# A change to a kernel

A Trainium2 kernel in raw Bass. Each change is traced through the code before it is run; then its result is given, and at the end why.

## The inputs

From the reference program:

~~~python
kernel_name = 'mk_decoder_preln_d1_seqx_r4_2e1123'
~~~

The reference program's inputs, by name, type and shape:

~~~text
x: float32 [32, 112, 256]
ctx_1024: float32 [32, 375, 256]
mask_BxSxS2_ik1: int32 [32, 112, 375]
L0_attn_norm1_w: float32 [256]
L0_attn_Wq: float32 [256, 256]
L0_attn_Wk: float32 [256, 256]
L0_attn_Wv: float32 [256, 256]
L0_attn_beta_w: float32 [256, 1]
L0_attn_beta_b: float32 [1]
L0_attn_Wo: float32 [256, 256]
L0_attn_alpha_logit: float32 [256]
L0_attn_norm2_w: float32 [256]
L0_attn_w_gate: float32 [256, 512]
L0_attn_w_up: float32 [256, 512]
L0_attn_w_down: float32 [512, 256]
L0_xattn_wq: float32 [256, 256]
L0_xattn_wk: float32 [256, 256]
L0_xattn_wv: float32 [256, 256]
L0_xattn_w_out: float32 [256, 256]
L0_ffn_gate_w: float32 [6, 256]
L0_ffn_gate_b: float32 [6]
L0_ffn_ew1: float32 [6, 256, 256]
L0_ffn_ew2: float32 [6, 256, 256]
L0_ffn_ew3: float32 [6, 256, 256]
L0_ffn_fc1: float32 [256, 256]
L0_ffn_fc2: float32 [256, 256]
L0_ffn_fc3: float32 [256, 256]
~~~

## The kernel

This version passes the check below. Parts that the changes do not touch are left out, as marked.

~~~python
from contextlib import ExitStack
import numpy as np
import concourse.bass as bass
from concourse import mybir
ALU = mybir.AluOpType
ACT = mybir.ActivationFunctionType
F32 = mybir.dt.float32
F32R = mybir.dt.float32r
BF16 = mybir.dt.bfloat16
I32 = mybir.dt.int32
AX = mybir.AxisListType.X
P = 128
B, T, D = 32, 112, 256
S2 = 375
HEADS, HD = 16, 16
FF = 512
NE, EW = 6, 256
GB = 4
G = B // GB
GT = GB * T
DC = D // P
FC = FF // P
KC = 3
KP = S2 // KC
S2E = S2 + 1
LEVELS = (2, 4, 8, 16, 32, 64)
BIG = float(2 ** 40)
ROWS = 3 * HD
HPB = 4
LN_EPS, RMS_EPS = 1e-5, 1e-6
M_SLNEG, M_SUNEG, M_LE, M_B1, M_BT = 0, 1, 2, 3, 4
N_MASKS = 5 + len(LEVELS)
# ... lines 33 to 47 left out
def decoder_layer(nc, io, out):
    with ExitStack() as ctx:
        def sb_in(scope):
            return lambda name, shape, dt=F32: scope.enter_context(nc.sbuf_tensor(name, shape, dt))
        def sem(name):
            return ctx.enter_context(nc.semaphore(name))
        sb = sb_in(ctx)
        bank = [ctx.enter_context(nc.psum_tensor(f"bank{i}", [P, 512], F32)) for i in range(8)]
        x = sb("x_res", [T, B, D])
        ident = sb("ident_sb", [P, P])
        pcol = sb("pcol", [P, 4, DC])
# ... lines 59 to 62 left out
        xwq = sb("xwq_sb", [P, DC, D])
        xwk = sb("xwk_sb", [P, DC, D])
# ... lines 65 to 70 left out
        stats = sb("stats", [T, GB, 6])
        mv = sb("mv", [T, GB, 2])
        rs = sb("rs", [T, 2, GB])
# ... lines 74 to 134 left out
        with ExitStack() as scope:
# ... lines 136 to 145 left out
            hid3 = w3("hid3", [P, 2, DC, GT])
        apart = {nc.gpsimd.engine: sem("pool_waited"), nc.vector.engine: sem("dve_waited")}
        names = """x_in w_in1 w_in2 w_in3 c_in setup_pool setup_dve setup_act alpha_t alpha_d
            stat1 var1 rs1 xn1 h1 ht_ps1 ht_act1 ht_dve1 q_ps k_ps v_ps q_sb va_sb v_scan tanh_b ksq kscale_a kscale_b kscale_c kscale
            kt_sb kT_ps vt_ps kT_sb vt_sb gram_ps aq_ps negs cmask tri0a tri0 aT_sb
            xps xsb tps_t tps_tt tri_up triT_up y_ps y_sb oT_ps oT_a oT_d wo_ps x1_sb x1_sq rms_a rms x_plus h2_sb h2t_ps h2t_a h2t_d
            g_ps u_ps silu hid_sb down_ps x_mlp""".split()
        s = {n: sem(n) for n in names}
        s2 = {n: sem("c_" + n) for n in """ctx0 ctx1 ready flags stat rs h hT_ps hT_sb q_ps q_hi q_lo k_ps k_hi k_lo v_ps v_sb qst0 qst1 kst0 kst1
            max_ps smax mt_ps negm negm_in sc_ps exp pv_done pv_ps pv_sb ot_ps rden on onT_ps onT_sb wo_ps x_new""".split()}
        s3 = {n: sem("e_" + n) for n in """stat rs h ht_ps ht_a ht_d lg_ps logit ex den prob cmp rank sel wsum gate g_ps u_ps silu hid d_ps x_new x_out""".split()}
        block = ctx.enter_context(nc.Block())
        def cols(j, width=T):
            return slice(j * width, (j + 1) * width)
        def over_rows(mask):
            return masks[:, mask, :].unsqueeze(1).broadcast_to([T, GB, T])
        def wait_apart(eng, semaphore, value):
            eng.wait_ge(semaphore, value)
            eng.sem_inc(apart[eng.engine], 1)
        def loaded(pair):
            return pair * 48 + 48
        def stacked(pair):
            return pair * 96 + 96
        @block.sync
        def _(sp):
            for g in range(G):
                sp.dma_start(x[:, g * GB:(g + 1) * GB, :], io["x"][g * GB:(g + 1) * GB].rearrange("b t d -> t b d")).then_inc(s["x_in"], 16)
            for tile, name in ((wq, "L0_attn_Wq"), (wk, "L0_attn_Wk"), (wv, "L0_attn_Wv"), (wo, "L0_attn_Wo"),
                               (wgate, "L0_attn_w_gate"), (wup, "L0_attn_w_up"), (wdown, "L0_attn_w_down")):
                sp.dma_start(tile[:], io[name].rearrange("(c p) n -> p c n", p=P)).then_inc(s["w_in1"], 16)
            sp.dma_start(wbeta[:], io["L0_attn_beta_w"]).then_inc(s["w_in1"], 16)
            for tile, name in ((xwq, "xwq"), (xwk, "xwk"), (xwv, "xwv"), (xwo, "xwo")):
# ... lines 178 to 183 left out
            def load_context(pair, par):
                b = pair * 2 + par
                ready = s2["ctx0"] if par == 0 else s2["ctx1"]
                sp.dma_start(ctxT[:, par], io["ctxT"][bass.ds(b, 1)].rearrange("a (c p) k -> p (a c) k", p=P)).then_inc(ready, 16)
                sp.dma_start(maskq[:, par, :], io["mask"][bass.ds(b, 1)].rearrange("a q k -> (a q) k")).then_inc(ready, 16)
                sp.dma_start(maskk[:, par], io["maskT"][bass.ds(b, 1)].rearrange("a (c p) q -> p (a c) q", p=KP)).then_inc(ready, 16)
            def spread_heads(pair, par):
                b = pair * 2 + par
                for tile, src, r, ready, done, n in ((qst, qhi, 0, "q_hi", "qst", T), (qst, qhi, 1, "q_hi", "qst", T), (qst, qlo, 2, "q_lo", "qst", T),
                                                  (kst, khi, 0, "k_hi", "kst", S2), (kst, klo, 1, "k_lo", "kst", S2), (kst, khi, 2, "k_hi", "kst", S2)):
                    sp.wait_ge(s2[ready], b + 1)
                    for m in range(DC):
                        dst = tile[par][r * HD:(r + 1) * HD, cols(m, HEADS // DC), 0:n]
                        sp.dma_start(dst.bitcast(F32), src[:, m].bitcast(F32)).then_inc(s2[f"{done}{par}"], 16)
            def spread_max(pair, par):
                b = pair * 2 + par
                sp.wait_ge(s2["negm"], b + 1)
                sp.dma_start(qst[par][ROWS:ROWS + 1].bitcast(F32), negm[:].bitcast(F32)).then_inc(s2["negm_in"], 16)
            load_context(0, 0)
            load_context(0, 1)
            sp.wait_ge(s2["ready"], 1)
            spread_heads(0, 0)
            with sp.Fori(0, B // 2 - 1) as pair:
                b = pair * 2
                for par in range(2):
                    spread_max(pair, par)
                    spread_heads(pair + par, 1 - par)
                    sp.wait_ge(s2["v_ps"], b + par + 1)
                    sp.wait_ge(s2["flags"], b + par + 1)
                    load_context(pair + 1, par)
            spread_max(B // 2 - 1, 0)
            spread_heads(B // 2 - 1, 1)
            spread_max(B // 2 - 1, 1)
            with sp.Fori(0, G) as g:
                sp.wait_ge(s3["x_new"], (g + 1) * (NE + 1))
                sp.dma_start(out[bass.ds(g * GB, GB)].rearrange("b t d -> t b d"), x[:, bass.ds(g * GB, GB), :]).then_inc(s3["x_out"], 16)
            sp.wait_ge(s3["x_out"], 16 * G)
        @block.gpsimd
        def _(pool):
            pool.dma_start(ident[:], io["ident"]).then_inc(s["c_in"], 16)
            pool.dma_start(masks[:], io["masks"]).then_inc(s["c_in"], 16)
            pool.dma_start(keep[:], io["keep"]).then_inc(s["c_in"], 16)
            for n, name in enumerate(("L0_attn_norm1_w", "L0_attn_norm2_w", "L0_attn_alpha_logit")):
                pool.dma_start(pcol[:, n, :], io[name]).then_inc(s["c_in"], 16)
            pool.dma_start(betab[:, 0:1], io["L0_attn_beta_b"].partition_broadcast(T)).then_inc(s["c_in"], 16)
            pool.dma_start(gateb[:], io["L0_ffn_gate_b"].partition_broadcast(T)).then_inc(s["c_in"], 16)
            nc.gpsimd.memset(half[:, 0, :], -0.5)
            nc.gpsimd.memset(half[:, 1, :], 0.5).then_inc(s["setup_pool"], 1)
            pool.wait_ge(s["setup_pool"], 1)
            with pool.Fori(0, G) as g:
                pool.wait_ge(s["var1"], g + 1)
# ... lines 235 to 249 left out
                nc.gpsimd.tensor_scalar(small[:, 5], small[:, 5], 1.0 / D, RMS_EPS, ALU.mult, ALU.add).then_inc(s["rms_a"], 1)
                pool.wait_ge(s["rms_a"], g + 1)
                nc.gpsimd.tensor_tensor(small[:, 5], small[:, 5], half[:, 0, :], op=ALU.pow).then_inc(s["rms"], 1)
                nc.gpsimd.tensor_tensor(x[:, bass.ds(g * GB, GB), :], x[:, bass.ds(g * GB, GB), :], x1[:], op=ALU.add).then_inc(s["x_plus"], 1)
            pool.wait_ge(s["x_mlp"], G)
            for i in range(2):
                nc.gpsimd.memset(kst[i][:].bitcast(F32), 1.0)
                nc.gpsimd.memset(vaug[i][:], 1.0)
            nc.gpsimd.tensor_scalar(negbig[:], ident[0:KP, 0:KP], -BIG, None, ALU.mult).then_inc(s2["ready"], 1)
            def mask_bias(pair, par):
                b = pair * 2 + par
                ready = s2["ctx0"] if par == 0 else s2["ctx1"]
                wait_apart(pool, ready, loaded(pair))
                nc.gpsimd.tensor_scalar(biasq[:, par, :], maskq[:, par, :], 1.0, -BIG, ALU.is_equal, ALU.mult)
                nc.gpsimd.tensor_scalar(flagk[:, par], maskk[:, par], 1.0, None, ALU.is_equal).then_inc(s2["flags"], 1)
            def rsqrt(b):
                pool.wait_ge(s2["stat"], b + 1)
                nc.gpsimd.tensor_tensor(rs[:, 0, 0:1], rs[:, 0, 0:1], half[:, 0, 0:1], op=ALU.pow).then_inc(s2["rs"], 1)
            rsqrt(0)
            mask_bias(0, 0)
            with pool.Fori(0, B // 2 - 1) as pair:
                b = pair * 2
                for par in range(2):
                    pool.wait_ge(s2["smax"], HEADS * (b + par) + 1)
                    mask_bias(pair + par, 1 - par)
                    rsqrt(b + par + 1)
            pool.wait_ge(s2["smax"], HEADS * (B - 2) + 1)
            mask_bias(B // 2 - 1, 1)
            rsqrt(B - 1)
            with pool.Fori(0, G) as g:
                pool.wait_ge(s3["stat"], g + 1)
                nc.gpsimd.tensor_tensor(rs[:, 0, :], rs[:, 0, :], half[:, 0, :], op=ALU.pow).then_inc(s3["rs"], 1)
        @block.tensor
        def _(pe):
            def transpose_in(src, b0, b1, done, last=True):
                for c in range(DC):
                    for j in range(GB):
                        mm = pe.transpose(bank[b0 if c == 0 else b1][:, cols(j)], src[:, j, cols(c, P)], ident[0:T, 0:T])
                mm.then_inc(done, 1)
# ... lines 289 to 386 left out
                mm.then_inc(s["down_ps"], 1)
            pe.wait_ge(s["w_in2"], 16 * 4)
            pe.nop().then_inc(s2["pv_done"], 2)
            def project(pair, par):
                b = pair * 2 + par
                ready = s2["ctx0"] if par == 0 else s2["ctx1"]
                pe.wait_ge(ready, loaded(pair))
                if not (isinstance(b, int) and b == 0):
                    pe.wait_ge(s2["smax"], b * HEADS)
                for m in range(DC):
                    for c in range(DC):
                        mm = pe.matmul(bank[4 + m][:, 0:S2], xwk[:, c, cols(m, P)], ctxT[:, par, c], start=c == 0, stop=c == DC - 1)
                mm.then_inc(s2["k_ps"], 1)
                pe.wait_ge(s2["h"], b + 1)
                for c in range(DC):
                    mm = pe.transpose(bank[7][:, cols(c)], h2[:, cols(c, P)], ident[0:T, 0:T])
                mm.then_inc(s2["hT_ps"], 1)
                pe.wait_ge(s2["hT_sb"], b + 1)
                for m in range(DC):
                    for c in range(DC):
                        mm = pe.matmul(bank[7][:, 2 * T + m * T:2 * T + (m + 1) * T], xwq[:, c, cols(m, P)], h2T[:, c], start=c == 0, stop=c == DC - 1)
                mm.then_inc(s2["q_ps"], 1)
                pe.wait_ge(s2["k_lo"], b + 1)
                for c3 in range(KC):
                    for c in range(DC):
                        mm = pe.matmul(bank[4 + c3 // 2][0:KP, cols(c3 % 2, D)], ctxT[:, par, c, cols(c3, KP)], xwv[:, c], start=c == 0, stop=c == DC - 1)
                mm.then_inc(s2["v_ps"], 1)
            def row_max(pair, par):
                b = pair * 2 + par
                pe.wait_ge(s2[f"qst{par}"], stacked(pair))
                pe.wait_ge(s2[f"kst{par}"], stacked(pair))
                pe.wait_ge(s2["v_sb"], b + 1)
                for hd in range(HEADS):
                    if hd >= 2:
                        pe.wait_ge(s2["smax"], HEADS * b + hd - 1)
                    pe.matmul(bank[4 + hd % 2][0:T, 0:S2E], qst[par][0:ROWS, hd], kst[par][0:ROWS, hd], start=True, stop=True).then_inc(s2["max_ps"], 1)
                pe.wait_ge(s2["smax"], HEADS * (b + 1))
                pe.wait_ge(s2["q_lo"], b + 1)
                pe.transpose(bank[7][0:HEADS, 0:T], smax[:], ident[0:T, 0:T]).then_inc(s2["mt_ps"], 1)
            def scores(pair, par, n):
                b = pair * 2 + par
                c3, hf = n // 2, n % 2
                if n == 0:
                    pe.wait_ge(s2["negm_in"], 16 * (b + 1))
                    pe.wait_ge(s2["flags"], b + 1)
                pe.wait_ge(s2["exp"], 6 * b + n + 1)
                for u in range(2):
                    bk = bank[2 * (n % 2) + u]
                    pe.matmul(bk[0:KP, 0:GT], negbig[:], flagk[:, par, c3, :].unsqueeze(1).broadcast_to([KP, HPB, T]), start=True, stop=False, skip_group_check=True)
                    for i in range(HPB):
                        hd = 8 * hf + HPB * u + i
                        mm = pe.matmul(bk[0:KP, cols(i)], kst[par][:, hd, cols(c3, KP)], qst[par][:, hd], start=False, stop=True, skip_group_check=True)
                mm.then_inc(s2["sc_ps"], 1)
            def weighted_values(pair, par, n):
                b = pair * 2 + par
                c3, hf = n // 2, n % 2
                pe.wait_ge(s2["exp"], 6 * b + n + 3)
                for i in range(2 * HPB):
                    hd = 8 * hf + i
                    row = 2 * HD * (hd % HPB)
                    mm = pe.matmul(bank[6][row:row + 2 * HD, cols(hd // HPB)], vaug[par][:, c3, hd], pr[n % 2][:, i],
                                   start=(c3 == 0 and hd < HPB), stop=(c3 == KC - 1), skip_group_check=True)
                mm.then_inc(s2["pv_done"], 1)
            def close_row(pair, par):
                b = pair * 2 + par
                pe.wait_ge(s2["pv_sb"], b + 1)
                for g4 in range(HPB):
                    mm = pe.transpose(bank[7][0:T, cols(g4, P)], pv[:, cols(g4)], ident[:])
                mm.then_inc(s2["ot_ps"], 1)
                pe.wait_ge(s2["on"], b + 1)
                for c in range(DC):
                    mm = pe.transpose(bank[7][:, cols(c)], on[:].rearrange("q h d -> q (h d)")[:, cols(c, P)], ident[0:T, 0:T])
                mm.then_inc(s2["onT_ps"], 1)
                pe.wait_ge(s2["onT_sb"], b + 1)
                for c in range(DC):
                    mm = pe.matmul(bank[7][0:T, 0:D], onT[:, c], xwo[:, c], start=c == 0, stop=c == DC - 1)
                mm.then_inc(s2["wo_ps"], 1)
            def attend(pair, par):
                b = pair * 2 + par
                row_max(pair, par)
                scores(pair, par, 0)
                for n in range(1, 6):
                    scores(pair, par, n)
                    weighted_values(pair, par, n - 1)
                weighted_values(pair, par, 5)
                close_row(pair, par)
            project(0, 0)
            with pe.Fori(0, B // 2 - 1) as pair:
                b = pair * 2
                for par in range(2):
                    attend(pair, par)
                    pe.wait_ge(s2["x_new"], b + par + 1)
                    project(pair + par, 1 - par)
            attend(B // 2 - 1, 0)
            pe.wait_ge(s2["x_new"], B - 1)
            project(B // 2 - 1, 1)
            attend(B // 2 - 1, 1)
            pe.wait_ge(s["w_in3"], 16 * (3 * (NE + 1) + 1))
            with pe.Fori(0, G) as g:
                pe.wait_ge(s3["h"], g + 1)
# ... lines 487 to 506 left out
                def contract(e):
                    pe.wait_ge(s3["hid"], DC * (NE + 1) * g + DC * (e + 1))
                    if e == 0:
                        pe.wait_ge(s3["logit"], g + 1)
                    if e >= 2:
                        pe.wait_ge(s3["x_new"], (NE + 1) * g + e - 1)
                    for j in range(GB):
                        for c in range(DC):
                            mm = pe.matmul(bank[2 * (e % 2) + j // 2][0:T, cols(j % 2, D)], hid3[:, e % 2, c, cols(j)], e2[:, e, c], start=c == 0, stop=c == DC - 1)
                    mm.then_inc(s3["d_ps"], 1)
# ... lines 517 to 522 left out
        def _(act):
# ... lines 524 to 528 left out
            with act.Fori(0, G) as g:
# ... lines 530 to 565 left out
                act.wait_ge(s["oT_ps"], g + 1)
                nc.scalar.copy(oT[:, 0], bank[6][:, 0:GT]).then_inc(s["oT_a"], 1)
                act.wait_ge(s["x1_sb"], g + 1)
                for j in range(GB):
                    last = nc.scalar.activation(kt[:, j], x1[:, j], ACT.Square, accum_out=small[:, 5, j:j + 1])
                last.then_inc(s["x1_sq"], 1)
                act.wait_ge(s["h2t_ps"], g + 1)
                nc.scalar.copy(hT[:, 0], bank[2][:, 0:GT]).then_inc(s["h2t_a"], 1)
                for m in range(FC):
                    act.wait_ge(s["g_ps"], FC * g + m + 1)
                    if m >= 2:
                        act.wait_ge(s["hid_sb"], FC * g + m - 1)
                    nc.scalar.activation(sg[:, m % 2], bank[4 + m % 2][:, 0:GT], ACT.Silu).then_inc(s["silu"], 1)
            def split_projections(pair, par):
                b = pair * 2 + par
                act.wait_ge(s2["k_ps"], b + 1)
                if not (isinstance(b, int) and b == 0):
                    act.wait_ge(s2[f"kst{1 - par}"], stacked(pair - 1 + par))
                    act.wait_ge(s2[f"qst{1 - par}"], stacked(pair - 1 + par))
                for m in range(DC):
                    last = nc.scalar.copy(khi[:, m], bank[4 + m][:, 0:S2])
                last.then_inc(s2["k_hi"], 1)
                act.wait_ge(s2["hT_ps"], b + 1)
                nc.scalar.copy(h2T[:], bank[7][:, 0:2 * T]).then_inc(s2["hT_sb"], 1)
                act.wait_ge(s2["q_ps"], b + 1)
                nc.scalar.copy(qhi[:], bank[7][:, 2 * T:4 * T]).then_inc(s2["q_hi"], 1)
                act.wait_ge(s2["v_ps"], b + 1)
                for c3 in range(KC):
                    last = nc.scalar.copy(vaug[par][:, c3, :, 0:HD], bank[4 + c3 // 2][0:KP, cols(c3 % 2, D)].rearrange("k (h d) -> k h d", d=HD))
                last.then_inc(s2["v_sb"], 1)
            def softmax_row(pair, par):
                b = pair * 2 + par
                act.wait_ge(s2["mt_ps"], b + 1)
                nc.scalar.mul(negm[:], bank[7][0:HEADS, 0:T], -1.0).then_inc(s2["negm"], 1)
                for n in range(6):
                    act.wait_ge(s2["sc_ps"], 6 * b + n + 1)
                    act.wait_ge(s2["pv_done"], 6 * b + n + 1)
                    for u in range(2):
                        last = nc.scalar.activation(pr[n % 2][:, HPB * u:HPB * (u + 1)], bank[2 * (n % 2) + u][0:KP, 0:GT], ACT.Exp, scale=1.0 / HD ** 0.5)
                    last.then_inc(s2["exp"], 1)
                act.wait_ge(s2["pv_done"], 6 * b + 8)
                nc.scalar.copy(pv[:], bank[6][:, 0:GT]).then_inc(s2["pv_sb"], 1)
                act.wait_ge(s2["onT_ps"], b + 1)
                nc.scalar.copy(onT[:], bank[7][:, 0:2 * T]).then_inc(s2["onT_sb"], 1)
            act.wait_ge(s2["ready"], 1)
            act.nop().then_inc(s2["exp"], 2)
            act.wait_ge(s["x_mlp"], G)
            split_projections(0, 0)
            with act.Fori(0, B // 2 - 1) as pair:
                b = pair * 2
                for par in range(2):
                    softmax_row(pair, par)
                    split_projections(pair + par, 1 - par)
            softmax_row(B // 2 - 1, 0)
            split_projections(B // 2 - 1, 1)
            softmax_row(B // 2 - 1, 1)
            with act.Fori(0, G) as g:
                act.wait_ge(s3["ht_ps"], g + 1)
                nc.scalar.copy(h3T[:, 0], bank[0][:, 0:GT]).then_inc(s3["ht_a"], 1)
                act.wait_ge(s3["logit"], g + 1)
                nc.scalar.activation(prob[:], logit[:], ACT.Exp, scale=-1.0).then_inc(s3["ex"], 1)
                for it in range(DC * (NE + 1)):
                    act.wait_ge(s3["g_ps"], DC * (NE + 1) * g + it + 1)
# ... lines 629 to 632 left out
        def _(dve):
# ... lines 634 to 650 left out
            def group_stats(g, done):
                for j in range(GB):
                    nc.vector.bn_stats(out=stats[:, j], in_=x[:, bass.ds(g * GB + j, 1), :].rearrange("t a d -> t (a d)")).then_inc(done, 1)
                wait_apart(dve, done, (GB + 1) * g + GB)
                for j in range(GB):
                    last = nc.vector.bn_aggr(out=mv[:, j], in_=stats[:, j])
                last.then_inc(done, 1)
                dve.wait_ge(done, (GB + 1) * (g + 1))
            with dve.Fori(0, G) as g:
# ... lines 660 to 691 left out
                NL = len(LEVELS)
# ... lines 693 to 729 left out
                dve.wait_ge(s["x_mlp"], g + 1)
            def x_row(b):
                return x[:, bass.ds(b, 1), :].rearrange("t a d -> t (a d)")
            def normalise(b):
                nc.vector.bn_stats(out=stats[:, 0], in_=x_row(b)).then_inc(s2["rden"], 1)
                wait_apart(dve, s2["rden"], 4 * b + 1)
                nc.vector.bn_aggr(out=mv[:, 0], in_=stats[:, 0]).then_inc(s2["rden"], 1)
                dve.wait_ge(s2["rden"], 4 * b + 2)
                nc.vector.tensor_scalar(rs[:, 0, 0:1], mv[:, 0, 1:2], LN_EPS, None, ALU.add).then_inc(s2["stat"], 1)
                dve.wait_ge(s2["rs"], b + 1)
                nc.vector.tensor_scalar(h2[:], x_row(b), mv[:, 0, 0:1], rs[:, 0, 0:1], ALU.subtract, ALU.mult).then_inc(s2["h"], 1)
            def split_projections_low(pair, par):
                b = pair * 2 + par
                dve.wait_ge(s2["k_hi"], b + 1)
                for m in range(DC):
                    last = nc.vector.tensor_tensor(klo[:, m], bank[4 + m][:, 0:S2], khi[:, m].bitcast(F32), op=ALU.subtract)
                last.then_inc(s2["k_lo"], 1)
                dve.wait_ge(s2["q_hi"], b + 1)
                nc.vector.tensor_tensor(qlo[:], bank[7][:, 2 * T:4 * T].rearrange("p (m q) -> p m q", m=DC), qhi[:].bitcast(F32), op=ALU.subtract).then_inc(s2["q_lo"], 1)
            def maxima(pair, par):
                b = pair * 2 + par
                dve.wait_ge(s2["flags"], b + 1)
                for hd in range(HEADS):
                    if hd >= 2:
                        dve.wait_ge(s2["smax"], HEADS * b + hd - 1)
                    wait_apart(dve, s2["max_ps"], HEADS * b + hd + 1)
                    nc.vector.tensor_tensor_reduce(out=junk[:, hd % 2, :], in0=bank[4 + hd % 2][0:T, 0:S2], in1=biasq[:, par, :], scale=1.0, scalar=-3e38,
                                                   op0=ALU.add, op1=ALU.max, accum_out=smax[:, hd:hd + 1]).then_inc(s2["smax"], 1)
            def finish_row(b):
                dve.wait_ge(s2["ot_ps"], b + 1)
                o = bank[7][0:T, :].rearrange("q (h d) -> q h d", h=HEADS)
                nc.vector.reciprocal(rden[:], o[:, :, HD:HD + 1]).then_inc(s2["rden"], 1)
                dve.wait_ge(s2["rden"], 4 * b + 3)
                nc.vector.tensor_tensor(on[:], o[:, :, 0:HD], rden[:].broadcast_to([T, HEADS, HD]), op=ALU.mult).then_inc(s2["on"], 1)
                dve.wait_ge(s2["wo_ps"], b + 1)
                nc.vector.tensor_tensor(x_row(b), x_row(b), bank[7][0:T, 0:D], op=ALU.add).then_inc(s2["x_new"], 1)
                nc.vector.memset(junk[:, 0, 0:1], 0.0).then_inc(s2["rden"], 1)
                dve.wait_ge(s2["rden"], 4 * b + 4)
            normalise(0)
            split_projections_low(0, 0)
            with dve.Fori(0, B // 2 - 1) as pair:
                b = pair * 2
                for par in range(2):
                    maxima(pair, par)
                    finish_row(b + par)
                    normalise(b + par + 1)
                    split_projections_low(pair + par, 1 - par)
            maxima(B // 2 - 1, 0)
            finish_row(B - 2)
            normalise(B - 1)
            split_projections_low(B // 2 - 1, 1)
            maxima(B // 2 - 1, 1)
            finish_row(B - 1)
            dve.wait_ge(s2["x_new"], B)
            with dve.Fori(0, G) as g:
                for j in range(GB):
                    nc.vector.bn_stats(out=stats[:, j], in_=x[:, bass.ds(g * GB + j, 1), :].rearrange("t a d -> t (a d)"))
                nc.vector.memset(junk[:, 0, 0:1], 0.0).then_inc(s3["den"], 1)
                wait_apart(dve, s3["den"], 3 * g + 1)
                for j in range(GB):
                    last = nc.vector.bn_aggr(out=mv[:, j], in_=stats[:, j])
                last.then_inc(s3["den"], 1)
                dve.wait_ge(s3["den"], 3 * g + 2)
                nc.vector.tensor_scalar(rs[:, 0, :], mv[:, :, 1], LN_EPS, None, ALU.add).then_inc(s3["stat"], 1)
                dve.wait_ge(s3["rs"], g + 1)
                for j in range(GB):
                    row = x[:, bass.ds(g * GB + j, 1), :].rearrange("t a d -> t (a d)")
# ... lines 797 to 826 left out
                def hidden(e):
                    for m in range(DC):
                        it = DC * e + m
                        dve.wait_ge(s3["silu"], DC * (NE + 1) * g + it + 1)
                        dve.wait_ge(s3["u_ps"], DC * (NE + 1) * g + it + 1)
                        if e >= 2 and m == 0:
                            dve.wait_ge(s3["d_ps"], (NE + 1) * g + e - 1)
                        nc.vector.tensor_tensor(hid3[:, e % 2, m], sg3[:, it % 2], bank[6 + it % 2][:, 0:GT], op=ALU.mult).then_inc(s3["hid"], 1)
                def accumulate(e):
                    dve.wait_ge(s3["d_ps"], (NE + 1) * g + e + 1)
                    if e > 0:
                        dve.wait_ge(s3["x_new"], (NE + 1) * g + e)
                    for j in range(GB):
                        row = x[:, bass.ds(g * GB + j, 1), :].rearrange("t a d -> t (a d)")
                        part = bank[2 * (e % 2) + j // 2][0:T, cols(j % 2, D)]
                        if e < NE:
                            last = nc.vector.scalar_tensor_tensor(out=row, in0=part, scalar=gate[:, j, e:e + 1], in1=row, op0=ALU.mult, op1=ALU.add)
                        else:
                            last = nc.vector.tensor_tensor(row, row, part, op=ALU.add)
                    last.then_inc(s3["x_new"], 1)
# ... lines 847 to 853 left out
def kernel(**inputs):
# ... lines 855 to 858 left out
    def split_heads(w):
        return np.ascontiguousarray(w.T.reshape(D, *heads_last).transpose(0, 1, 3, 2).reshape(D, D))
# ... lines 861 to 878 left out
    io = {n: nc.dram_tensor(f"in_{n}", a.shape, mybir.dt.from_np(a.dtype), kind="ExternalInput").ap() for n, a in arrays.items()}
    out = nc.dram_tensor("out", (B, T, D), F32, kind="ExternalOutput").ap()
# ... lines 881 to 884 left out
~~~

## The check

Each version is built for the chip and then run in the instruction-level simulator with its race detector on. The run must end, and the outputs must be finite and agree with the reference within bounds. A version can fail by a data race, a semaphore race, a deadlock, NaN or inf, wrong values, a read of memory that it has not written, or a refusal by the build. The simulator fills memory that was never written with NaN and refuses most reads of bytes that still belong to an earlier tile.

## Change 1, to the kernel above

~~~diff
--- before.py
+++ after.py
@@ -52,7 +52,8 @@
         def sem(name):
             return ctx.enter_context(nc.semaphore(name))
         sb = sb_in(ctx)
-        bank = [ctx.enter_context(nc.psum_tensor(f"bank{i}", [P, 512], F32)) for i in range(8)]
+        psum = ctx.enter_context(nc.psum_tensor("psum", [P, 8, 512], F32))
+        bank = [psum[:, i, :] for i in range(8)]
         x = sb("x_res", [T, B, D])
         ident = sb("ident_sb", [P, P])
         pcol = sb("pcol", [P, 4, DC])
@@ -151,7 +152,7 @@
             xps xsb tps_t tps_tt tri_up triT_up y_ps y_sb oT_ps oT_a oT_d wo_ps x1_sb x1_sq rms_a rms x_plus h2_sb h2t_ps h2t_a h2t_d
             g_ps u_ps silu hid_sb down_ps x_mlp""".split()
         s = {n: sem(n) for n in names}
-        s2 = {n: sem("c_" + n) for n in """ctx0 ctx1 ready flags stat rs h hT_ps hT_sb q_ps q_hi q_lo k_ps k_hi k_lo v_ps v_sb qst0 qst1 kst0 kst1
+        s2 = {n: sem("c_" + n) for n in """ctx0 ctx1 ready bn flags stat rs h hT_ps hT_sb q_ps q_hi q_lo k_ps k_hi k_lo v_ps v_sb qst0 qst1 kst0 kst1
             max_ps smax mt_ps negm negm_in sc_ps exp pv_done pv_ps pv_sb ot_ps rden on onT_ps onT_sb wo_ps x_new""".split()}
         s3 = {n: sem("e_" + n) for n in """stat rs h ht_ps ht_a ht_d lg_ps logit ex den prob cmp rank sel wsum gate g_ps u_ps silu hid d_ps x_new x_out""".split()}
         block = ctx.enter_context(nc.Block())
@@ -203,17 +204,28 @@
             load_context(0, 1)
             sp.wait_ge(s2["ready"], 1)
             spread_heads(0, 0)
-            with sp.Fori(0, B // 2 - 1) as pair:
-                b = pair * 2
+            def load_ahead(pair, par):
+                b = pair * 2 + par
+                sp.wait_ge(s2["v_ps"], b + 2)
+                sp.wait_ge(s2["flags"], b + 2)
+                load_context(pair + 1 + par, 1 - par)
+            sp.wait_ge(s2["v_ps"], 1)
+            sp.wait_ge(s2["flags"], 1)
+            load_context(1, 0)
+            spread_heads(0, 1)
+            spread_max(0, 0)
+            with sp.Fori(0, B // 2 - 2) as pair:
                 for par in range(2):
-                    spread_max(pair, par)
-                    spread_heads(pair + par, 1 - par)
-                    sp.wait_ge(s2["v_ps"], b + par + 1)
-                    sp.wait_ge(s2["flags"], b + par + 1)
-                    load_context(pair + 1, par)
-            spread_max(B // 2 - 1, 0)
-            spread_heads(B // 2 - 1, 1)
-            spread_max(B // 2 - 1, 1)
+                    load_ahead(pair, par)
+                    spread_max(pair + par, 1 - par)
+                    spread_heads(pair + 1, par)
+            last = B // 2 - 1
+            load_ahead(last - 1, 0)
+            spread_max(last - 1, 1)
+            spread_heads(last, 0)
+            spread_max(last, 0)
+            spread_heads(last, 1)
+            spread_max(last, 1)
             with sp.Fori(0, G) as g:
                 sp.wait_ge(s3["x_new"], (g + 1) * (NE + 1))
                 sp.dma_start(out[bass.ds(g * GB, GB)].rearrange("b t d -> t b d"), x[:, bass.ds(g * GB, GB), :]).then_inc(s3["x_out"], 16)
@@ -265,17 +277,19 @@
             def rsqrt(b):
                 pool.wait_ge(s2["stat"], b + 1)
                 nc.gpsimd.tensor_tensor(rs[:, 0, 0:1], rs[:, 0, 0:1], half[:, 0, 0:1], op=ALU.pow).then_inc(s2["rs"], 1)
-            rsqrt(0)
-            mask_bias(0, 0)
-            with pool.Fori(0, B // 2 - 1) as pair:
-                b = pair * 2
+            for par in range(2):
+                mask_bias(0, par)
+                rsqrt(par)
+            def two_ahead(pair, par):
+                b = pair * 2 + par
+                rsqrt(b + 2)
+                pool.wait_ge(s2["sc_ps"], 6 * (b + 1))
+                mask_bias(pair + 1, par)
+            with pool.Fori(0, B // 2 - 2) as pair:
                 for par in range(2):
-                    pool.wait_ge(s2["smax"], HEADS * (b + par) + 1)
-                    mask_bias(pair + par, 1 - par)
-                    rsqrt(b + par + 1)
-            pool.wait_ge(s2["smax"], HEADS * (B - 2) + 1)
-            mask_bias(B // 2 - 1, 1)
-            rsqrt(B - 1)
+                    two_ahead(pair, par)
+            for par in range(2):
+                two_ahead(B // 2 - 2, par)
             with pool.Fori(0, G) as g:
                 pool.wait_ge(s3["stat"], g + 1)
                 nc.gpsimd.tensor_tensor(rs[:, 0, :], rs[:, 0, :], half[:, 0, :], op=ALU.pow).then_inc(s3["rs"], 1)
@@ -387,41 +401,47 @@
                 mm.then_inc(s["down_ps"], 1)
             pe.wait_ge(s["w_in2"], 16 * 4)
             pe.nop().then_inc(s2["pv_done"], 2)
-            def project(pair, par):
-                b = pair * 2 + par
-                ready = s2["ctx0"] if par == 0 else s2["ctx1"]
-                pe.wait_ge(ready, loaded(pair))
-                if not (isinstance(b, int) and b == 0):
-                    pe.wait_ge(s2["smax"], b * HEADS)
-                for m in range(DC):
-                    for c in range(DC):
-                        mm = pe.matmul(bank[4 + m][:, 0:S2], xwk[:, c, cols(m, P)], ctxT[:, par, c], start=c == 0, stop=c == DC - 1)
-                mm.then_inc(s2["k_ps"], 1)
+            def project_k(pair, par, m):
+                b = pair * 2 + par
+                if m == 0:
+                    pe.wait_ge(s2["ctx0"] if par == 0 else s2["ctx1"], loaded(pair))
+                for c in range(DC):
+                    mm = pe.matmul(bank[4 + m][:, 0:S2], xwk[:, c, cols(m, P)], ctxT[:, par, c], start=c == 0, stop=c == DC - 1)
+                if m == DC - 1:
+                    mm.then_inc(s2["k_ps"], 1)
+            def transpose_h(pair, par):
+                b = pair * 2 + par
                 pe.wait_ge(s2["h"], b + 1)
                 for c in range(DC):
-                    mm = pe.transpose(bank[7][:, cols(c)], h2[:, cols(c, P)], ident[0:T, 0:T])
+                    mm = pe.transpose(bank[6][:, cols(c)], h2[:, cols(c, P)], ident[0:T, 0:T])
                 mm.then_inc(s2["hT_ps"], 1)
+            def project_q(pair, par):
+                b = pair * 2 + par
                 pe.wait_ge(s2["hT_sb"], b + 1)
                 for m in range(DC):
                     for c in range(DC):
-                        mm = pe.matmul(bank[7][:, 2 * T + m * T:2 * T + (m + 1) * T], xwq[:, c, cols(m, P)], h2T[:, c], start=c == 0, stop=c == DC - 1)
+                        mm = pe.matmul(bank[6][:, (DC + m) * T:(DC + m + 1) * T], xwq[:, c, cols(m, P)], h2T[:, c], start=c == 0, stop=c == DC - 1)
                 mm.then_inc(s2["q_ps"], 1)
+            def project_v(pair, par):
+                b = pair * 2 + par
                 pe.wait_ge(s2["k_lo"], b + 1)
                 for c3 in range(KC):
                     for c in range(DC):
                         mm = pe.matmul(bank[4 + c3 // 2][0:KP, cols(c3 % 2, D)], ctxT[:, par, c, cols(c3, KP)], xwv[:, c], start=c == 0, stop=c == DC - 1)
                 mm.then_inc(s2["v_ps"], 1)
-            def row_max(pair, par):
-                b = pair * 2 + par
-                pe.wait_ge(s2[f"qst{par}"], stacked(pair))
-                pe.wait_ge(s2[f"kst{par}"], stacked(pair))
-                pe.wait_ge(s2["v_sb"], b + 1)
-                for hd in range(HEADS):
+            def row_max(pair, par, heads):
+                b = pair * 2 + par
+                for hd in heads:
+                    if hd == 0:
+                        pe.wait_ge(s2[f"qst{par}"], stacked(pair))
+                        pe.wait_ge(s2[f"kst{par}"], stacked(pair))
+                        pe.wait_ge(s2["v_sb"], b + 1)
                     if hd >= 2:
                         pe.wait_ge(s2["smax"], HEADS * b + hd - 1)
                     pe.matmul(bank[4 + hd % 2][0:T, 0:S2E], qst[par][0:ROWS, hd], kst[par][0:ROWS, hd], start=True, stop=True).then_inc(s2["max_ps"], 1)
+            def transpose_max(pair, par):
+                b = pair * 2 + par
                 pe.wait_ge(s2["smax"], HEADS * (b + 1))
-                pe.wait_ge(s2["q_lo"], b + 1)
                 pe.transpose(bank[7][0:HEADS, 0:T], smax[:], ident[0:T, 0:T]).then_inc(s2["mt_ps"], 1)
             def scores(pair, par, n):
                 b = pair * 2 + par
@@ -440,6 +460,8 @@
             def weighted_values(pair, par, n):
                 b = pair * 2 + par
                 c3, hf = n // 2, n % 2
+                if n == 0 and not (isinstance(b, int) and b == B - 1):
+                    pe.wait_ge(s2["q_lo"], b + 2)
                 pe.wait_ge(s2["exp"], 6 * b + n + 3)
                 for i in range(2 * HPB):
                     hd = 8 * hf + i
@@ -447,40 +469,76 @@
                     mm = pe.matmul(bank[6][row:row + 2 * HD, cols(hd // HPB)], vaug[par][:, c3, hd], pr[n % 2][:, i],
                                    start=(c3 == 0 and hd < HPB), stop=(c3 == KC - 1), skip_group_check=True)
                 mm.then_inc(s2["pv_done"], 1)
-            def close_row(pair, par):
+            def transpose_o(pair, par):
                 b = pair * 2 + par
                 pe.wait_ge(s2["pv_sb"], b + 1)
+                if isinstance(b, int) and b == B - 1:
+                    pe.wait_ge(s2["x_new"], b)
+                else:
+                    pe.wait_ge(s2["negm"], b + 2)
                 for g4 in range(HPB):
                     mm = pe.transpose(bank[7][0:T, cols(g4, P)], pv[:, cols(g4)], ident[:])
                 mm.then_inc(s2["ot_ps"], 1)
+            def transpose_on(pair, par):
+                b = pair * 2 + par
                 pe.wait_ge(s2["on"], b + 1)
                 for c in range(DC):
                     mm = pe.transpose(bank[7][:, cols(c)], on[:].rearrange("q h d -> q (h d)")[:, cols(c, P)], ident[0:T, 0:T])
                 mm.then_inc(s2["onT_ps"], 1)
+            def project_out(pair, par):
+                b = pair * 2 + par
                 pe.wait_ge(s2["onT_sb"], b + 1)
                 for c in range(DC):
                     mm = pe.matmul(bank[7][0:T, 0:D], onT[:, c], xwo[:, c], start=c == 0, stop=c == DC - 1)
                 mm.then_inc(s2["wo_ps"], 1)
-            def attend(pair, par):
-                b = pair * 2 + par
-                row_max(pair, par)
+            def step(pair, par, ahead):
+                b = pair * 2 + par
+                nxt = (pair + par, 1 - par)
                 scores(pair, par, 0)
                 for n in range(1, 6):
                     scores(pair, par, n)
+                    if n >= 2 and ahead >= 1:
+                        row_max(*nxt, range(4 * (n - 2), 4 * (n - 2) + 2))
                     weighted_values(pair, par, n - 1)
+                    if n >= 2 and ahead >= 1:
+                        row_max(*nxt, range(4 * (n - 2) + 2, 4 * (n - 2) + 4))
                 weighted_values(pair, par, 5)
-                close_row(pair, par)
-            project(0, 0)
-            with pe.Fori(0, B // 2 - 1) as pair:
-                b = pair * 2
+                if ahead >= 2:
+                    pe.wait_ge(s2["smax"], HEADS * (b + 2))
+                    project_k(pair + 1, par, 0)
+                if ahead >= 1:
+                    if not (isinstance(b, int) and b == 0):
+                        pe.wait_ge(s2["x_new"], b)
+                    transpose_max(*nxt)
+                if ahead >= 2:
+                    project_k(pair + 1, par, 1)
+                transpose_o(pair, par)
+                if ahead >= 2:
+                    transpose_h(pair + 1, par)
+                    project_q(pair + 1, par)
+                transpose_on(pair, par)
+                if ahead >= 2:
+                    project_v(pair + 1, par)
+                project_out(pair, par)
+            for par in range(2):
+                if par == 1:
+                    pe.wait_ge(s2["v_sb"], 1)
+                    pe.wait_ge(s2["q_lo"], 1)
+                project_k(0, par, 0)
+                project_k(0, par, 1)
+                transpose_h(0, par)
+                project_q(0, par)
+                project_v(0, par)
+            pe.wait_ge(s2["v_sb"], 2)
+            row_max(0, 0, range(HEADS))
+            transpose_max(0, 0)
+            step(0, 0, 2)
+            step(0, 1, 2)
+            with pe.Fori(1, B // 2 - 1) as pair:
                 for par in range(2):
-                    attend(pair, par)
-                    pe.wait_ge(s2["x_new"], b + par + 1)
-                    project(pair + par, 1 - par)
-            attend(B // 2 - 1, 0)
-            pe.wait_ge(s2["x_new"], B - 1)
-            project(B // 2 - 1, 1)
-            attend(B // 2 - 1, 1)
+                    step(pair, par, 2)
+            step(B // 2 - 1, 0, 1)
+            step(B // 2 - 1, 1, 0)
             pe.wait_ge(s["w_in3"], 16 * (3 * (NE + 1) + 1))
             with pe.Fori(0, G) as g:
                 pe.wait_ge(s3["h"], g + 1)
@@ -576,49 +634,58 @@
                     if m >= 2:
                         act.wait_ge(s["hid_sb"], FC * g + m - 1)
                     nc.scalar.activation(sg[:, m % 2], bank[4 + m % 2][:, 0:GT], ACT.Silu).then_inc(s["silu"], 1)
-            def split_projections(pair, par):
-                b = pair * 2 + par
-                act.wait_ge(s2["k_ps"], b + 1)
-                if not (isinstance(b, int) and b == 0):
-                    act.wait_ge(s2[f"kst{1 - par}"], stacked(pair - 1 + par))
-                    act.wait_ge(s2[f"qst{1 - par}"], stacked(pair - 1 + par))
-                for m in range(DC):
-                    last = nc.scalar.copy(khi[:, m], bank[4 + m][:, 0:S2])
-                last.then_inc(s2["k_hi"], 1)
-                act.wait_ge(s2["hT_ps"], b + 1)
-                nc.scalar.copy(h2T[:], bank[7][:, 0:2 * T]).then_inc(s2["hT_sb"], 1)
-                act.wait_ge(s2["q_ps"], b + 1)
-                nc.scalar.copy(qhi[:], bank[7][:, 2 * T:4 * T]).then_inc(s2["q_hi"], 1)
-                act.wait_ge(s2["v_ps"], b + 1)
-                for c3 in range(KC):
-                    last = nc.scalar.copy(vaug[par][:, c3, :, 0:HD], bank[4 + c3 // 2][0:KP, cols(c3 % 2, D)].rearrange("k (h d) -> k h d", d=HD))
-                last.then_inc(s2["v_sb"], 1)
-            def softmax_row(pair, par):
+            def split_projections(pair, par, part):
+                b = pair * 2 + par
+                if part == "k":
+                    act.wait_ge(s2["k_ps"], b + 1)
+                    if not (isinstance(b, int) and b == 0):
+                        act.wait_ge(s2[f"kst{1 - par}"], stacked(pair - 1 + par))
+                        act.wait_ge(s2[f"qst{1 - par}"], stacked(pair - 1 + par))
+                    for m in range(DC):
+                        last = nc.scalar.copy(khi[:, m], bank[4 + m][:, 0:S2])
+                    last.then_inc(s2["k_hi"], 1)
+                    act.wait_ge(s2["hT_ps"], b + 1)
+                    nc.scalar.copy(h2T[:], bank[6][:, 0:2 * T]).then_inc(s2["hT_sb"], 1)
+                    act.wait_ge(s2["q_ps"], b + 1)
+                    nc.scalar.copy(qhi[:], bank[6][:, 2 * T:4 * T]).then_inc(s2["q_hi"], 1)
+                else:
+                    act.wait_ge(s2["v_ps"], b + 1)
+                    for c3 in range(KC):
+                        last = nc.scalar.copy(vaug[par][:, c3, :, 0:HD], bank[4 + c3 // 2][0:KP, cols(c3 % 2, D)].rearrange("k (h d) -> k h d", d=HD))
+                    last.then_inc(s2["v_sb"], 1)
+            def negate_max(pair, par):
                 b = pair * 2 + par
                 act.wait_ge(s2["mt_ps"], b + 1)
                 nc.scalar.mul(negm[:], bank[7][0:HEADS, 0:T], -1.0).then_inc(s2["negm"], 1)
+            def step(pair, par, ahead):
+                b = pair * 2 + par
                 for n in range(6):
                     act.wait_ge(s2["sc_ps"], 6 * b + n + 1)
                     act.wait_ge(s2["pv_done"], 6 * b + n + 1)
-                    for u in range(2):
-                        last = nc.scalar.activation(pr[n % 2][:, HPB * u:HPB * (u + 1)], bank[2 * (n % 2) + u][0:KP, 0:GT], ACT.Exp, scale=1.0 / HD ** 0.5)
-                    last.then_inc(s2["exp"], 1)
+                    nc.scalar.activation(pr[n % 2][:].rearrange("k (u i) q -> k u (i q)", u=2), psum[0:KP, 2 * (n % 2):2 * (n % 2) + 2, 0:GT], ACT.Exp,
+                                         scale=1.0 / HD ** 0.5).then_inc(s2["exp"], 1)
                 act.wait_ge(s2["pv_done"], 6 * b + 8)
                 nc.scalar.copy(pv[:], bank[6][:, 0:GT]).then_inc(s2["pv_sb"], 1)
+                if ahead >= 1:
+                    negate_max(pair + par, 1 - par)
+                if ahead >= 2:
+                    split_projections(pair + 1, par, "k")
                 act.wait_ge(s2["onT_ps"], b + 1)
                 nc.scalar.copy(onT[:], bank[7][:, 0:2 * T]).then_inc(s2["onT_sb"], 1)
+                if ahead >= 2:
+                    split_projections(pair + 1, par, "v")
             act.wait_ge(s2["ready"], 1)
             act.nop().then_inc(s2["exp"], 2)
             act.wait_ge(s["x_mlp"], G)
-            split_projections(0, 0)
+            for par in range(2):
+                split_projections(0, par, "k")
+                split_projections(0, par, "v")
+            negate_max(0, 0)
             with act.Fori(0, B // 2 - 1) as pair:
-                b = pair * 2
                 for par in range(2):
-                    softmax_row(pair, par)
-                    split_projections(pair + par, 1 - par)
-            softmax_row(B // 2 - 1, 0)
-            split_projections(B // 2 - 1, 1)
-            softmax_row(B // 2 - 1, 1)
+                    step(pair, par, 2)
+            step(B // 2 - 1, 0, 1)
+            step(B // 2 - 1, 1, 0)
             with act.Fori(0, G) as g:
                 act.wait_ge(s3["ht_ps"], g + 1)
                 nc.scalar.copy(h3T[:, 0], bank[0][:, 0:GT]).then_inc(s3["ht_a"], 1)
@@ -731,21 +798,25 @@
             def x_row(b):
                 return x[:, bass.ds(b, 1), :].rearrange("t a d -> t (a d)")
             def normalise(b):
-                nc.vector.bn_stats(out=stats[:, 0], in_=x_row(b)).then_inc(s2["rden"], 1)
-                wait_apart(dve, s2["rden"], 4 * b + 1)
-                nc.vector.bn_aggr(out=mv[:, 0], in_=stats[:, 0]).then_inc(s2["rden"], 1)
-                dve.wait_ge(s2["rden"], 4 * b + 2)
+                nc.vector.bn_stats(out=stats[:, 0], in_=x_row(b)).then_inc(s2["bn"], 1)
+                wait_apart(dve, s2["bn"], 2 * b + 1)
+                nc.vector.bn_aggr(out=mv[:, 0], in_=stats[:, 0]).then_inc(s2["bn"], 1)
+                dve.wait_ge(s2["bn"], 2 * b + 2)
                 nc.vector.tensor_scalar(rs[:, 0, 0:1], mv[:, 0, 1:2], LN_EPS, None, ALU.add).then_inc(s2["stat"], 1)
                 dve.wait_ge(s2["rs"], b + 1)
+                if not (isinstance(b, int) and b == 0):
+                    dve.wait_ge(s2["hT_ps"], b)
                 nc.vector.tensor_scalar(h2[:], x_row(b), mv[:, 0, 0:1], rs[:, 0, 0:1], ALU.subtract, ALU.mult).then_inc(s2["h"], 1)
-            def split_projections_low(pair, par):
+            def low_k(pair, par):
                 b = pair * 2 + par
                 dve.wait_ge(s2["k_hi"], b + 1)
                 for m in range(DC):
                     last = nc.vector.tensor_tensor(klo[:, m], bank[4 + m][:, 0:S2], khi[:, m].bitcast(F32), op=ALU.subtract)
                 last.then_inc(s2["k_lo"], 1)
+            def low_q(pair, par):
+                b = pair * 2 + par
                 dve.wait_ge(s2["q_hi"], b + 1)
-                nc.vector.tensor_tensor(qlo[:], bank[7][:, 2 * T:4 * T].rearrange("p (m q) -> p m q", m=DC), qhi[:].bitcast(F32), op=ALU.subtract).then_inc(s2["q_lo"], 1)
+                nc.vector.tensor_tensor(qlo[:], bank[6][:, 2 * T:4 * T].rearrange("p (m q) -> p m q", m=DC), qhi[:].bitcast(F32), op=ALU.subtract).then_inc(s2["q_lo"], 1)
             def maxima(pair, par):
                 b = pair * 2 + par
                 dve.wait_ge(s2["flags"], b + 1)
@@ -755,31 +826,36 @@
                     wait_apart(dve, s2["max_ps"], HEADS * b + hd + 1)
                     nc.vector.tensor_tensor_reduce(out=junk[:, hd % 2, :], in0=bank[4 + hd % 2][0:T, 0:S2], in1=biasq[:, par, :], scale=1.0, scalar=-3e38,
                                                    op0=ALU.add, op1=ALU.max, accum_out=smax[:, hd:hd + 1]).then_inc(s2["smax"], 1)
-            def finish_row(b):
+            def normalise_heads(b):
                 dve.wait_ge(s2["ot_ps"], b + 1)
                 o = bank[7][0:T, :].rearrange("q (h d) -> q h d", h=HEADS)
                 nc.vector.reciprocal(rden[:], o[:, :, HD:HD + 1]).then_inc(s2["rden"], 1)
-                dve.wait_ge(s2["rden"], 4 * b + 3)
+                dve.wait_ge(s2["rden"], b + 1)
                 nc.vector.tensor_tensor(on[:], o[:, :, 0:HD], rden[:].broadcast_to([T, HEADS, HD]), op=ALU.mult).then_inc(s2["on"], 1)
+            def add_row(b):
                 dve.wait_ge(s2["wo_ps"], b + 1)
                 nc.vector.tensor_tensor(x_row(b), x_row(b), bank[7][0:T, 0:D], op=ALU.add).then_inc(s2["x_new"], 1)
-                nc.vector.memset(junk[:, 0, 0:1], 0.0).then_inc(s2["rden"], 1)
-                dve.wait_ge(s2["rden"], 4 * b + 4)
-            normalise(0)
-            split_projections_low(0, 0)
+            def step(pair, par, ahead):
+                b = pair * 2 + par
+                if ahead >= 2:
+                    normalise(b + 2)
+                if ahead >= 1:
+                    maxima(pair + par, 1 - par)
+                normalise_heads(b)
+                if ahead >= 2:
+                    low_k(pair + 1, par)
+                    low_q(pair + 1, par)
+                add_row(b)
+            for par in range(2):
+                normalise(par)
+                low_k(0, par)
+                low_q(0, par)
+            maxima(0, 0)
             with dve.Fori(0, B // 2 - 1) as pair:
-                b = pair * 2
                 for par in range(2):
-                    maxima(pair, par)
-                    finish_row(b + par)
-                    normalise(b + par + 1)
-                    split_projections_low(pair + par, 1 - par)
-            maxima(B // 2 - 1, 0)
-            finish_row(B - 2)
-            normalise(B - 1)
-            split_projections_low(B // 2 - 1, 1)
-            maxima(B // 2 - 1, 1)
-            finish_row(B - 1)
+                    step(pair, par, 2)
+            step(B // 2 - 1, 0, 1)
+            step(B // 2 - 1, 1, 0)
             dve.wait_ge(s2["x_new"], B)
             with dve.Fori(0, G) as g:
                 for j in range(GB):
~~~

### Trace

1. Hunks in order.
- `bank` becomes eight slices of one `psum` [P, 8, 512].
- A semaphore `bn` is added.
- SP: contexts load earlier, and `spread_max`/`spread_heads` are reordered.
- Pool: `mask_bias` and `rsqrt` run two rows ahead.
- PE: `project` is split, h and q move from bank 7 to bank 6, and `row_max` of row b+1 is interleaved into row b.
- ACT: `split_projections` is split, one Exp covers two banks, and `negate_max` is separate.
- DVE: `rden` is split into `bn` and `rden`, the memset fence goes, and `step` is new.

2. `psum`. Each slice is 512 fp32, or 2 KiB, so slice i is exactly bank i and the total is 16 KiB per partition. The Exp reads `psum[0:KP, 2*(n%2):2*(n%2)+2, 0:GT]`, shape [125, 2, 448]. The output rearrangement of [125, 8, 112] has the same shape. The Trainium skill (Advanced Engine Details) says one instruction may read multiple PSUM banks, and 896 elements is below ScalarE's 4K PSUM limit. `sc_ps` fires after the last matmul of both banks. Scores n waits `exp >= 6b+n+1`; with the seed of 2, that is the Exp of n-2. The operand is legal and ordered.

3. SP row numbers. The prologue runs heads 0, load 2, heads 1, max 0. Loop step b runs load b+3, max b+1, heads b+2. At b=0: load 3, max 1, heads 2. At b=13: load 16, max 14, heads 15. At b=27: load 30, max 28, heads 29. The tail runs load 31, max 29, heads 30, max 30, heads 31, max 31. Every row occurs once.
 Load b+3 replaces row b+1. `v_ps >= b+2` covers PE's last ctxT read, and `flags >= b+2` covers Pool's mask reads.

4. Does heads b+2 overwrite qst/kst still in use by scores(b)? It waits for `k_hi` and `q_hi` of b+2. ACT makes those in step b after `pv_done >= 6b+8`, hence after every scores(b) matmul. `spread_max` of b+1 writes only partition 48, which `row_max` (0:ROWS = 0:48) does not read. Its earlier readers, scores(b-1), precede `transpose_max` of b+1 on PE. Closed by `pv_done`.
 `negm` is rewritten for b+2 in ACT step b+1, after `sc_ps`. PE's scores(b+1) waited `negm_in >= 16*(b+2)`, so the DMA has read it.

5. Pool. `two_ahead` at b waits `sc_ps >= 6*(b+1)` before replacing `biasq`/`flagk` of row b. That covers the flagk reads of the six scores calls. Scores(b) also needed `negm_in`, hence all 16 maxima of b. Rows 2..31 are produced by pairs 0..14, with 0 and 1 in the prologue. The removed `smax` waits are thereby replaced.

6. Bank 6. The prologue transposes h(0) and projects q(0). PE then waits `q_lo >= 1` before row 1; `hT_sb` covers ACT's copy, and DVE's `low_q` follows `q_hi`. In step b, pv starts with `q_lo >= b+2`, so q(b+1) is consumed. At b=0 the value is 2 and at b=30 it is 32. At b=31 the wait is skipped, but 32 was already met.
 `transpose_h` of b+2 follows `transpose_o(b)`, which waits `pv_sb >= b+1`. No other write enters the bank during pv, and `start` at c3=0, hd<4 clears each of the four quadrants, so stale bits from h and q do not add.

7. Bank 7, step b: `transpose_max(b+1)` waits `x_new >= b`, which is add_row(b-1). At b=0 there is no wait, but the only earlier content is the max of row 0. Could ACT still be reading it? Scores(0) waited `negm_in >= 16`, which follows `negm`.
 `transpose_o` waits `negm >= b+2`. At b=30 that is 32, produced by the ahead=1 call; b=31 waits `x_new >= 31` instead. `transpose_on` waits `on`, and `project_out` waits `onT_sb`. Every handover has its own wait.

8. Banks 4 and 5. Head 0 of `row_max` waits `v_sb >= b+1` for its row, and heads from 2 on wait `smax`. Ranges for n=2..5 give 0-1, 2-3, ..., 14-15: sixteen heads. `project_k(b+2, 0)` waits `smax >= 16*(b+2)`; `project_v` waits `k_lo`, following ACT's `k_hi`. In the prologue, row 1 waits `v_sb >= 1` and `row_max(0)` waits `v_sb >= 2`. Nothing is overwritten while read.

9. DVE. `bn` counts 2 per row (waits 2b+1, 2b+2), and `rden` counts 1 per row (wait b+1). What did the removed memset and `4*b+4` wait protect? The next row's statistics read a different x row. Reuse of `rden` is separated by `ot_ps` of the next row, behind `on`. The last phase is preceded by `x_new >= B`.
 `h2` gets the new wait `hT_ps >= b`: row 1 waits 1, row 2 waits 2, row 31 waits 31. `mv`/`rs` are rewritten for b+3 only after `low_q(b+2)`, whose `q_hi` depends on that `h`. `smax` columns for b+2 are written after `max_ps` from matmuls behind PE's `transpose_max(b+1)`; the skill states that matmuls complete in program order. The `junk` reuse rides on the same chain.

10. Split tiles. `khi`/`qhi` for b+2 wait on both stacks of b+1; in the prologue, row 1 waits 96 on `kst0` and `qst0`. `klo`/`qlo` follow those. `h2T` for b+2 waits for `hT_ps`, behind `project_q(b+1)` on PE. `vaug[par]` is rewritten after `pv_done >= 6b+8`. `onT`, `on` and `pv` are each rewritten behind PE signals of the following row, after their reads.

11. Is there a cycle? In step 0, PE needs heads 1 for `row_max(1)` and max 0 for scores(0). SP reaches heads 1 after `v_ps >= 1` and `flags >= 1`, both in the prologue. Max 0 needs only `negate_max(0)`.
 PE then needs context 2 (loaded), DVE's normalise(2) (Pool's `rsqrt(2)` precedes its `sc_ps` wait), ACT's negm(1), and h and k of row 2. ACT handles negm, k, h, q, onT, v in PE's order of max, k, h, q, on, v. DVE does heads, `low_k`, `low_q`, `add_row`, and `project_v` needs only `low_k`.
 In a middle step b=13, `load_ahead` needs `v_ps >= 15` from PE step 12 and flags 15, which needs `sc_ps` 78 = scores(12); neither depends on max 14. At the end, ahead=1 and 0 drop the matching work on all engines. No cycle appears.

12. Left-out lines: some uses of `bank[...]` and the declarations of `pr` and `biasq` are unseen; printed uses slice them legally. The riskiest new access is pv entering bank 6 over q(b+1), closed by `pe.wait_ge(s2["q_lo"], b + 2)`. Next is the early overwrite of `flagk`, closed by `sc_ps`. No fault was found, so a pass is forecast, with residual doubt for an overlooked pair or an unseen use of `bank`.

Verdict before the run: it passes the check (chance of passing: 87 in 100).

### Result

The version passed the check.

## Why change 1 passed

A near version failed with a data race:

~~~text
PsumBankConflict: PSUM bank conflict (core 0): PE WRITE(psum) and the earlier DVE READ(psum) both use PSUM bank 7, partitions 0-31, and nothing orders them: the earlier instruction is DVE instruction #1869 and engine PE is only synchronized with DVE instructions through #1868.
Prior Instruction I-3426 : DVE TensorTensor wait:S[c_wo_ps]>=31 out=[dt.float32@x_res_set+7680:[[8192, 112], [1, 256]]] in=[dt.float32@x_res_set+7680:[[8192, 112], [1, 256]], dt.float32@psum_set+3584:[[4096, 112], [1, 256]]] op=AluOpType.add  update:S[c_x_new]++1
[cut]
~~~

From that version to this one:

~~~diff
--- before.py
+++ after.py
@@ -473,5 +473,7 @@
                 b = pair * 2 + par
                 pe.wait_ge(s2["pv_sb"], b + 1)
-                if not (isinstance(b, int) and b == B - 1):
+                if isinstance(b, int) and b == B - 1:
+                    pe.wait_ge(s2["x_new"], b)
+                else:
                     pe.wait_ge(s2["negm"], b + 2)
                 for g4 in range(HPB):
~~~

The weakest place is bank 7 at the final row. In ordinary steps PE runs `pe.wait_ge(s2["x_new"], b)` just before `transpose_max`, so `add_row(b-1)` has read bank 7 before PE writes it again. That wait sits under `if ahead >= 1`. The last call, `step(B // 2 - 1, 1, 0)`, has b = 31 and ahead = 0: there is no `transpose_max`, and no further row's `negm` to wait for. The branch `pe.wait_ge(s2["x_new"], b)` in `transpose_o` supplies the missing order, x_new >= 31.

The near version lacks that branch. At b = 31 its `transpose_o` waits only for `pv_sb`, an ACT signal that does not follow `add_row(30)`. The message names I-3426, which waits `c_wo_ps` >= 31 and updates `c_x_new`: `add_row(30)`. Its input at psum+3584 = 7 × 512 is bank 7. The PE write is not named; it is likely the first transpose of `transpose_o` at b = 31. PE was synchronized with DVE through #1868, likely the multiply that increments `on`, one instruction short of the read.

The rule is the message's: two engines' accesses to one PSUM bank and partition range must be ordered. The Trainium skill's PSUM page says such an overlap raises `PSUM_COLLISION` on the chip; this pair there is not run.

The trace in hindsight. The forecast was right. Step 7 decided it: "b=31 waits `x_new >= 31` instead" quotes the protection that the near version lacks, though in one clause and without saying that ahead = 0 drops the ordinary `x_new` wait. Step 12 ranked bank 6's `q_lo` wait as riskiest, while the near run failed at bank 7.

Recounted: x_new 31 for row 30, stacked(0) = 96, sc_ps 78 for row 12, and sixteen heads from the ranges.

Step 12's doubt about unseen uses of `bank` and the declarations of `pr` and `biasq` rested on left-out lines; the pass settles it for the check. It settles nothing about the chip.

To carry over. When a pipelined loop shares a PSUM bank between rows, run the last, reduced step by hand: a wait placed inside a branch for the next row disappears with that branch, so the bank's previous reader on another engine needs a wait there, unless an earlier wait already covers it.
